# A change to a kernel

A Trainium2 kernel in raw Bass. Each change is traced through the code before it is run; then its result is given, and at the end why.

## The inputs

From the reference program:

~~~python
kernel_name = 'mk_adaln_ffn_d2_seqx_r4_87d449'
~~~

The reference program's inputs, by name, type and shape:

~~~text
x: float32 [64, 64, 1024]
cond_128: float32 [64, 128]
fside_S_0: float32 [64]
L0_cond_weight: float32 [64, 16, 9]
L0_cond_c_weight: float32 [64, 128]
L0_ffn_weight: float32 [1024, 1024]
L1_cond_W0: float32 [128, 128]
L1_cond_b0: float32 [128]
L1_cond_W1: float32 [128, 128]
L1_cond_b1: float32 [128]
L1_cond_W2: float32 [128, 8]
L1_cond_b2: float32 [8]
L1_cond_weight: float32 [8, 64, 64, 1]
L1_cond_bias_k: float32 [8, 64]
L1_ffn_W: float32 [1024, 1024]
L1_ffn_b: float32 [1024]
L1_ffn_A: float32 [1024, 32]
L1_ffn_Bmat: float32 [32, 1024]
L1_ffn_LiMEs: float32 [8, 32]
~~~

## The kernel

This version passes the check below. Parts that the changes do not touch are left out, as marked.

~~~python
from contextlib import ExitStack
import numpy as np
import concourse.bass as bass
from concourse import mybir
F32 = mybir.dt.float32
F16 = mybir.dt.float16
BF16 = mybir.dt.bfloat16
U32 = mybir.dt.uint32
I32 = mybir.dt.int32
ALU = mybir.AluOpType
ACT = mybir.ActivationFunctionType
AX = mybir.AxisListType
P = 128
B, CH, L = 64, 64, 1024
GRP, CG = 4, 16
TAPS = 9
PH = 8
MB = L // PH
MW = MB + 1
NT = B // 2
NL = L // P
HALF = L // 2
NK, HID = 8, 128
R, E = 32, 8
ZR = R + E
NTOK = B * CH
NANCH = NTOK // 2
NJ = NANCH // P
ZW = 64 + ZR
QMAX = 127.0
MAGIC = 12582912.0
EXPMASK = 0x7F800000
TOP = 13
RING = 6
# ... lines 35 to 37 left out
W_ABS, W_BOUND, W_SPLIT = 3, 11, 13
# ... lines 39 to 45 left out
def program(nc, x, x_phases, conv_taps, pack, w_rows, w_q, mix_w, w_b, b_ffn, out):
    ctx = ExitStack()
    with ctx:
        ctx.enter_context(nc.allow_non_contiguous_dma(reason="small weights"))
        def sb(name, shape, dt):
            return ctx.enter_context(nc.sbuf_tensor(name, shape, dt))
        sems = {}
        def sem(name):
            if name not in sems:
                sems[name] = ctx.enter_context(nc.semaphore(name))
            return sems[name]
        def wait(eng, name, val):
            if val > 0:
                eng.wait_ge(sem(name), val)
        ffn_wT = sb("ffn_wT", [P, 2, NL, L], F16)
        wq_nat = ffn_wT[:, :, :, :].rearrange("p a c l -> p (a c l)").bitcast(F32)
        ring = sb("ring", [P, RING, L], F32)
        ring_flat = ring[:, :, :].rearrange("p s l -> p (s l)")
        x2_cols = ring_flat.bitcast(F16).rearrange("p (s h c t) -> p s h c t", s=RING, h=2, c=NL)
        kw = ring_flat[0:NK, 2 * L:6 * L]
        wqT = sb("wqT", [P, PH, L], BF16)
# ... lines 67 to 69 left out
        zT = sb("zT", [P, NTOK], F32)
# ... lines 71 to 76 left out
        yqT = sb("yqT", [P, PH, P], BF16)
        f16 = sb("f16", [P, L], F16)
        x1 = sb("x1", [P, 2, L], F32)
        wst = sb("wst", [P, 2, L], F32)
        wsc_b = sb("wsc_b", [P, L], F32)
        bias_b = sb("bias_b", [P, L], F32)
        wsum_b = sb("wsum_b", [P, L], F32)
        row_bias = sb("row_bias", [P, L], F32)
        b_rank = row_bias[0:R, :]
        ident = sb("ident", [P, P], F32)
# ... lines 87 to 92 stand in the diff
        kw_flat = sb("kw_flat", [P, 256], F32)
        ybias = sb("ybias", [P, B, GRP], F32)
        agg_b = sb("agg_b", [B, CH], F32)
        mixb_col = sb("mixb_col", [P, NT], F32)
        h0 = sb("h0", [HID, B], F32)
        h1 = sb("h1", [HID, B], F32)
        att = sb("att", [B, NK], F32)
# ... lines 100 to 107 stand in the diff
        z_w = sb("z_w", [P, NL, ZW], F16)
        z_col = sb("z_col", [P, 1], F32)
        scal = sb("scal", [P, 1], F32)
# ... lines 111 to 121 left out
        rowmax = sb("rowmax", [P, 8], F32)
        chanmax = sb("chanmax", [8, CG], F32)
# ... lines 124 to 130 stand in the diff
        bound = sb("bound", [P, 2], F32)
        t_up = sb("t_up", [P, 4], F32)
        t_down = sb("t_down", [P, NT], F32)
        unscale = sb("unscale", [P, NT], F32)
        z_lo = sb("z_lo", [ZR, P], F32)
        gate_w = sb("gate_w", [ZR, 2 * E], F32)
        limes_n = sb("limes_n", [E, R], F32)
        b_parts = sb("b_parts", [3 * R, L], F16)
# ... lines 139 to 143 left out
        gsm = sb("gsm", [P, 6, NJ], F32)
# ... lines 145 to 150 left out
        def bank(n, k=1):
            return ps[:, n * 512:(n + k) * 512]
        ps_conv, ps_mix, ps_tr, ps_small, ps_dense = bank(0, 2), bank(2, 2), bank(4), bank(5), bank(6, 2)
        ps_trb = ps_tr.bitcast(BF16)
        ps_g = bank(2, 4)
# ... lines 156 to 176 left out
        def _(sp):
# ... lines 178 to 206 left out
            sp.wait_ge(sem("mixT_zeroed"), 2)
            for h in range(2):
                for e in range(2):
                    sp.dma_start(mixT[e * CH:(e + 1) * CH, :, e * CH + 32 * h:e * CH + 32 * h + 32],
                                 agg_dram[h].rearrange("(t e) i o -> e i t o", e=2)[e]).then_inc(sem("mixT_loaded"), 16)
            sp.wait_ge(sem("agg_b_ready"), 1)
            sp.dma_start(aggb_dram.rearrange("(b o) -> b o", o=CH), agg_b[:, :]).then_inc(sem("agg_b_saved"), 16)
            sp.wait_ge(sem("agg_b_saved"), 16)
            sp.dma_start(zT[64:ZW, :], aggb_dram.rearrange("(a n) -> a n", a=1).to_broadcast([ZR, NTOK])).then_inc(sem("z_bias_loaded"), 16)
            sp.dma_start(mixb_col[:, :], aggb_dram.rearrange("(t p) -> p t", p=P)).then_inc(sem("mixb_col_loaded"), 16)
            def save_x1(t):
                wait(sp, "x1_ready", 2 * t + 2)
                sp.dma_start(x1_dram[t], x1[:, t % 2, :]).then_inc(sem(f"x1_saved{t % 2}"), 16)
            def save_x2(t):
# ... lines 221 to 232 stand in the diff
            def fetch_x1(n):
                t = ORDER[n]
                if n < 3:
                    sp.wait_ge(sem("conv_ready"), NT)
                elif n < 6:
                    sp.wait_ge(sem("x1_ready"), 2 * NT)
                elif n < NXB:
                    sp.wait_ge(sem("mix_ready"), 2 * NT)
                else:
                    sp.wait_ge(sem(f"xb_moved{n % NXB}"), 32 * (n // NXB))
                sp.wait_ge(sem(f"x1_saved{t % 2}"), 16 * (t // 2 + 1))
                sp.dma_start(xb(n), x1_dram[t]).then_inc(sem(f"xb_moved{n % NXB}"), 16)
# ... lines 245 to 251 left out
            for c in range(1, NT + 2):
# ... lines 253 to 264 left out
                if c == 2:
                    sp.dma_start(bias_b[:, :], b_ffn.rearrange("(a l) -> a l", a=1).to_broadcast([P, L])).then_inc(sem("bias_loaded"), 16)
# ... lines 267 to 271 left out
            for n in range(RING, NT):
                if n >= NXB:
                    fetch_x1(n)
                fetch_x2(n)
# ... lines 276 to 291 stand in the diff
                    last = mm(ps_mix[:, o * P:(o + 1) * P], wq_scale[:, o:o + 1].to_broadcast([P, P]), ident[:, :], start=True, stop=True)
                last.then_inc(sem("wsc_psum"), 1)
            def agg_weights(j):
# ... lines 295 to 299 left out
                for h in range(2):
                    o = 32 * h + 8 * j
                    last = mm(bank(3 + j % 2)[h * B:(h + 1) * B, :], attT[:, :], kw[:, o * CH:(o + 8) * CH], start=True, stop=True)
                last.then_inc(sem("agg_psum"), 1)
            def conv(t):
# ... lines 305 to 307 left out
                for g in range(GRP):
                    if g % 2 == 0:
                        wait(pe, "f_ready", 2 * t - 3 + g // 2)
                    o = ps_conv[:, g * 2 * MB:(g + 1) * 2 * MB]
# ... lines 312 to 325 stand in the diff
            def mix(t, h):
                if t == 0 and h == 0:
                    pe.wait_ge(sem("mixT_loaded"), 64)
                wait(pe, "x1_ready", 2 * t + 2)
                wait(pe, "lo_ready", 2 * t - 1 + h)
                for k in range(4):
                    ck = 4 * h + k
                    last = mm(ps_mix[:, ck * P:(ck + 1) * P], x1[:, t % 2, ck * P:(ck + 1) * P], mixT[:, t, :], start=True, stop=True)
                last.then_inc(sem("mix_ready"), 1)
            def int_product(t, h):
                wait(pe, "yqT_ready", t + 1)
# ... lines 337 to 343 stand in the diff
            def max_rows(t):
                wait(pe, "rowmax_ready", t + 1)
                wait(pe, "bound_ready", 2 * (t - 2) + 1)
# ... lines 347 to 354 stand in the diff
                    for k in range(NL):
# ... lines 356 to 373 stand in the diff
                        pe.wait_ge(sem("w_lo_ready"), NL)
                        pe.wait_ge(sem("wsum_ready"), 1)
                    if n == 1:
                        pe.wait_ge(sem("f_ready"), 2 * NT)
                    if n < RING:
                        pe.wait_ge(sem("lo_ready"), 2 * (KEPT + n) + 2)
                    else:
                        pe.wait_ge(sem(f"x2_moved{x2_slot(n)}"), 16 * (len(range(x2_slot(n), KEPT, RING)) + n // RING))
                    wait(pe, "folded", 2 * n - 3 + h)
                o = dense_bank(n, h)
                for k in range(lo, hi):
                    for i, (a, w) in enumerate(((0, 0), (0, 1), (1, 0))):
                        last = mm(o, x2_cols[:, x2_slot(n), a, k, :], ffn_wT[:, w, k, h * HALF:(h + 1) * HALF],
                                  start=k == 0 and i == 0, stop=k == NL - 1 and i == 2)
# ... lines 388 to 394 stand in the diff
            last.then_inc(sem("ctx_psum"), 1)
            mm(bank(2)[:, 0:B], pk[:, PACK["mw0"]], pk[:, PACK["condT"]], start=True, stop=True).then_inc(sem("mlp_psum"), 1)
            pe.wait_ge(sem("h_act"), 1)
# ... lines 398 to 435 stand in the diff
                    pe.wait_ge(sem("s_top_ready"), 1)
                    mm(ps_small[:, 300:305], s_top[:, 0:1].to_broadcast([5, P]), ident[0:5, 0:5], start=True, stop=True).then_inc(sem("s_top_psum"), 1)
# ... lines 438 to 443 stand in the diff
                    tr(ps_small[0:1, 160:288], w_max[:, :], ident[:, :]).then_inc(sem("w_top_psum"), 1)
                if c > 2:
                    tokens_out(c - 1)
                if c == W_BOUND:
                    pe.wait_ge(sem("bound_ready"), 2 * (c - 2) + 1)
                    pe.wait_ge(sem("w_top_ready"), 1)
                    mm(ps_small[:, 300:301], w_top[:, 0:1].to_broadcast([1, P]), ident[0:1, 0:1], start=True, stop=True).then_inc(sem("w_top_psum"), 1)
# ... lines 451 to 453 left out
                max_rows(c)
                int_product(c - 1, 1)
# ... lines 456 to 462 stand in the diff
                        last = mm(bank(6 + h), ones_f[:, :], wsum_b[:, h * HALF:(h + 1) * HALF], start=True, stop=True)
                    last.then_inc(sem("wsum_psum"), 1)
# ... lines 465 to 467 left out
            mix(NT - 2, 0)
            mix(NT - 2, 1)
# ... lines 470 to 496 stand in the diff
            dense(1, 1, 0, 2)
            pe.wait_ge(sem("g_top_ready"), 1)
            mm(ps_small[:, 128:130], g_top[:, 0:1].to_broadcast([2, P]), ident[0:2, 0:2], start=True, stop=True).then_inc(sem("g_top_psum"), 1)
# ... lines 500 to 503 left out
            for j in range(NJ):
                last = tr(ps_g[0:E, j * P:(j + 1) * P], gate[:, 7, j, :], ident[:, :])
            last.then_inc(sem("gateT_psum"), 1)
            dense(3, 0, 0, 5)
            for k in (3, 0, 1, 2):
                pe.wait_ge(sem("gateT_ready"), 2)
                mm(ps_g[0:R, k * 512:(k + 1) * 512], limes_n[:, :], gateT[k // 2][:, (k % 2) * 512:(k % 2 + 1) * 512],
# ... lines 511 to 520 left out
            def delta(n):
# ... lines 522 to 527 left out
                for h in range(2):
                    last = mm(delta_bank(n, h), z_parts[:, t * P:(t + 1) * P], b_parts[:, h * HALF:(h + 1) * HALF], start=True, stop=True)
# ... lines 530 to 548 left out
                    delta(n)
                    dense(n, 1, 2, 8)
# ... lines 551 to 564 stand in the diff
                  bank(3 + j % 2).rearrange("b (o i) -> b o i", o=8), ACT.Copy).then_inc(sem("agg_ready"), 1)
            def row_sums(t):
                wait(act, "x1_ready", 2 * t + 2)
                wait(act, "total_psum", t - 1)
                wait(act, "x1sum_ready", t)
                wait(act, "w_abs_ready", min(t + 2 - W_ABS, NL))
                A(abs_junk[:, :], x1[:, t % 2, :], ACT.Abs, accum_out=x1sum[:, t % 2:t % 2 + 1]).then_inc(sem("x1sum_ready"), 1)
            def tokens_sb(t):
                wait(act, "yqT_psum", t + 1)
                wait(act, "acc_ready", 2 * t)
                A(yqT[:, :, :].rearrange("m p (s c) -> m s p c", s=8),
                  ps_trb.rearrange("m (s p c) -> m s p c", s=8, p=PH), ACT.Copy).then_inc(sem("yqT_ready"), 1)
            def high(t, h):
                wait(act, "mix_ready", 2 * t + 1 + h)
# ... lines 579 to 585 stand in the diff
            def scale_rows(t):
                wait(act, "yinv_ready", t + 1)
                wait(act, "yq_ready", t)
                for s in range(8):
                    last = A(yv[:, s, :], yb[:, s, :], ACT.Copy, scale=yinv[:, s:s + 1])
                last.then_inc(sem("yv_ready"), 1)
            def w_abs(k):
                act.wait_ge(sem(f"w_loaded{k % 2}"), 16 * (k // 2 + 1))
                act.wait_ge(sem("x1sum_ready"), k + W_ABS - 1)
                A(abs_junk[:, :], wst[:, k % 2, :], ACT.Abs, accum_out=w_part[:, k:k + 1]).then_inc(sem("w_abs_ready"), 1)
            def w_high(k):
                act.wait_ge(sem("w_scale_ready"), 2)
                act.wait_ge(sem(f"w_loaded{k % 2}"), 16 * ((NL + k) // 2 + 1))
                A(ffn_wT[:, 0, k, :], wst[:, k % 2, :], ACT.Copy, scale=w_up[:, 0:1]).then_inc(sem("w_hi_ready"), 1)
            def token_bias(n):
# ... lines 601 to 605 left out
                A(row_bias[:, :], wsum_b[:, :], ACT.Copy, scale=mixb_col[:, t:t + 1]).then_inc(sem("row_bias_ready"), 1)
            def z_bias(k):
                if k == 0:
                    act.wait_ge(sem("z_bias_loaded"), 16)
                    act.wait_ge(sem("z_col_ready"), 1)
# ... lines 611 to 647 stand in the diff
            scale_rows(1)
            for c in range(2, NT):
                row_sums(c - 2)
                tokens_sb(c - 1)
                if c == 2:
                    act.wait_ge(sem("s_scale_ready"), 2)
                    act.wait_ge(sem("z_w_zeroed"), 1)
                    A(z_w[:, :, 0:R], pk[:, PACK["a"]].rearrange("p (k r) -> p k r", k=NL), ACT.Copy, scale=s_up[:, 1:2]).then_inc(sem("rank_hi_ready"), 1)
                    A(z_w[:, :, R:ZR], pk[:, PACK["w8"]].rearrange("p (k r) -> p k r", k=NL), ACT.Copy, scale=s_up[:, 0:1]).then_inc(sem("rank_hi_ready"), 1)
                high(c - 2, 0)
                high(c - 2, 1)
# ... lines 659 to 666 stand in the diff
                        A(b_parts[n * R:(n + 1) * R, :], b_rank, ACT.Copy, scale=s_up[0:R, 3:4]).then_inc(sem("rank_hi_ready"), 1)
                if 0 <= c - W_ABS < NL:
                    w_abs(c - W_ABS)
                if c == W_BOUND + 1:
                    act.wait_ge(sem("wsum_psum"), 1)
                    A(wsum_b[:, :], ps_dense, ACT.Copy).then_inc(sem("wsum_ready"), 1)
# ... lines 673 to 719 left out
            for h in range(2):
                act.wait_ge(sem("out_ready"), 2 * NT - 1 + h)
                act.dma_start(out_t[ORDER[NT - 1]][:, h * HALF:(h + 1) * HALF], xb(NT - 1)[:, h * HALF:(h + 1) * HALF]).then_inc(sem("last_saved"), 16)
# ... lines 723 to 725 left out
        @block.gpsimd
        def _(pool):
# ... lines 728 to 762 stand in the diff
                    wait(pool, f"x_loaded{t % 3}", 16 * (t // 3 + 1))
                    wait(pool, "mix_ready", 2 * t - 2)
                    wait(pool, "x1sum_ready", t - 1)
                    wait(pool, f"x1_saved{t % 2}", 16 * (t // 2))
                s = slice(h * HALF, (h + 1) * HALF)
                g.tensor_tensor(x1[:, t % 2, s], x_in[:, t % 3, s], f16[:, s], ALU.add).then_inc(sem("x1_ready"), 1)
            def w_acc(k):
                pool.wait_ge(sem(f"w_loaded{k % 2}"), 16 * (k // 2 + 1))
                if k == 0:
                    g.tensor_scalar(wsum_b[:, :], wst[:, 0, :], 0.0, None, ALU.add).then_inc(sem("w_acc_ready"), 1)
                else:
                    pool.wait_ge(sem("w_acc_ready"), k)
                    g.tensor_tensor(wsum_b[:, :], wsum_b[:, :], wst[:, k % 2, :], ALU.add).then_inc(sem("w_acc_ready"), 1)
# ... lines 776 to 804 left out
        def _(dve):
            v = nc.vector
            chain = [0]
            def link(ins):
# ... lines 809 to 829 stand in the diff
                                pk[:, PACK["fside"]].unsqueeze(2).to_broadcast([P, GRP, B]), ALU.add).then_inc(sem("ybias_ready"), 1)
                dve.wait_ge(sem("ybias_ready"), 1)
            def attention_logits():
                dve.wait_ge(sem("mlp_psum"), 3)
                v.tensor_tensor(att[:, :], bank(2)[0:B, 128:128 + NK], pk[0:B, PACK["mb2"]], ALU.add).then_inc(sem("att_logits_ready"), 1)
                dve.wait_ge(sem("att_logits_ready"), 1)
                v.tensor_reduce(att_s[:, 0:1], att[:, :], AX.X, ALU.max, negate=True).then_inc(sem("att_logits_ready"), 1)
            def attention():
                dve.wait_ge(sem("att_exp_ready"), 1)
                link(v.tensor_reduce(att_s[:, 1:2], att_e[:, :], AX.X, ALU.add))
                link(v.reciprocal(att_s[:, 2:3], att_s[:, 1:2]))
                v.tensor_scalar(att[:, :], att_e[:, :], att_s[:, 2:3], None, ALU.mult).then_inc(sem("att_ready"), 1)
# ... lines 842 to 866 left out
            def conv_bias(t):
                wait(dve, "conv_ready", t + 1)
                wait(dve, "yv_ready", t)
                v.tensor_tensor(yb[:, :, :].rearrange("p (b g) m -> p b g m", b=2), ps_conv.rearrange("p (g b m) -> p b g m", g=GRP, b=2),
                                ybias[:, 2 * t:2 * t + 2, :].unsqueeze(3).to_broadcast([P, 2, GRP, MB]), ALU.add).then_inc(sem("yb_ready"), 1)
            def row_max(t):
                wait(dve, "yb_ready", t + 1)
                wait(dve, "rowmaxT_ready", t)
                v.tensor_reduce(rowmax[:, :], yb[:, :, :], AX.X, ALU.max, apply_absolute_value=True).then_inc(sem("rowmax_ready"), 1)
            def chan_max(t):
                wait(dve, "rowmaxT_ready", t + 1)
                wait(dve, "max_psum", t)
                v.tensor_reduce(chanmax[:, :], ps_small[0:8, 0:P].rearrange("p (a c) -> p c a", a=PH), AX.X, ALU.max).then_inc(sem("chanmax_half"), 1)
                wait(dve, "chanmax_half", t + 1)
                v.tensor_copy(chanmax_rep[:, :, :], chanmax[:, :].unsqueeze(1).to_broadcast([8, PH, CG])).then_inc(sem("chanmax_ready"), 1)
# ... lines 882 to 888 stand in the diff
                wait(dve, "yv_ready", t)
                v.reciprocal(yinv[:, :], yscale[:, :]).then_inc(sem("yinv_ready"), 1)
            def rounded(t):
                wait(dve, "yv_ready", t + 1)
                wait(dve, "yqT_psum", t)
                v.tensor_scalar(yq[:, :, :].rearrange("p s m -> p (s m)"), yv[:, :, :].rearrange("p s m -> p (s m)"), MAGIC, -MAGIC,
                                ALU.add, ALU.add).then_inc(sem("yq_ready"), 1)
            def layer0(t, h):
# ... lines 897 to 900 left out
                wait(dve, "x1_ready", 2 * t + h - 1)
                s = slice(h * HALF, (h + 1) * HALF)
# ... lines 903 to 909 stand in the diff
                v.tensor_scalar(t_up[:, t % 4:t % 4 + 1].bitcast(I32), bound[:, 1:2].bitcast(I32), -1.0, float((254 + TOP) << 23), ALU.mult, ALU.add).then_inc(sem("t_ready"), 1)
                v.tensor_scalar(t_down[:, t:t + 1].bitcast(I32), bound[:, 1:2].bitcast(I32), float(-(TOP << 23)), None, ALU.add).then_inc(sem("t_ready"), 1)
            def low(t, h):
                wait(dve, "hi_ready", 2 * t + h + 1)
                v.scalar_tensor_tensor(x2_cols[:, t % RING, 1, 4 * h:4 * h + 4, :].rearrange("p k t -> p (k t)"), bank(2 + h),
# ... lines 915 to 929 stand in the diff
                t = ORDER[n]
# ... lines 931 to 973 stand in the diff
                    v.tensor_reduce(s_top[:, :], ps_small[0:5, 160:288], AX.X, ALU.max).then_inc(sem("s_top_ready"), 1)
                conv_bias(c)
                if c == 2:
                    small_scales()
                if c == W_BOUND:
                    dve.wait_ge(sem("w_top_psum"), 1)
                    v.tensor_reduce(w_top[:, :], ps_small[0:1, 160:288], AX.X, ALU.max).then_inc(sem("w_top_ready"), 1)
                tile_scale(c - 2)
                if c == W_BOUND:
                    dve.wait_ge(sem("w_top_psum"), 2)
                    link(v.tensor_scalar(w_exp[:, :], ps_small[:, 300:301], 1e-20, None, ALU.max))
                    link(v.tensor_scalar(w_exp[:, :].bitcast(U32), w_exp[:, :].bitcast(U32), EXPMASK, None, ALU.bitwise_and))
                    v.tensor_scalar(w_up[:, :].bitcast(I32), w_exp[:, :].bitcast(I32), -1.0, float((254 + TOP) << 23), ALU.mult, ALU.add).then_inc(sem("w_scale_ready"), 1)
                    v.tensor_scalar(w_down[:, :].bitcast(I32), w_exp[:, :].bitcast(I32), float(-(TOP << 23)), None, ALU.add).then_inc(sem("w_scale_ready"), 1)
                row_max(c)
# ... lines 989 to 997 left out
                    delta_weights()
# ... lines 999 to 1012 stand in the diff
            link(v.tensor_scalar(unscale[:, :], t_down[:, :], w_down[:, 0:1], None, ALU.mult))
            low(NT - 1, 0)
# ... lines 1015 to 1023 stand in the diff
            v.tensor_scalar(d_log, logits[:, :, 1, :], s_down[:, 1:2], None, ALU.mult).then_inc(sem("logits_read"), 1)
            dve.wait_ge(sem("bias_loaded"), 16)
            link(v.tensor_tensor(h_log, h_log, bias_b[:, 0:E].unsqueeze(1).to_broadcast([P, NJ, E]), ALU.add))
            v.tensor_reduce(gmx[:, 0:1], h_log, AX.XY, ALU.max, apply_absolute_value=True).then_inc(sem("gmax_ready"), 1)
            dve.wait_ge(sem("logits_read"), 1)
            v.tensor_reduce(gmx[:, 1:2], d_log, AX.XY, ALU.max, apply_absolute_value=True).then_inc(sem("gmax_ready"), 1)
            dve.wait_ge(sem("g_top_psum"), 1)
            v.tensor_reduce(g_top[:, :], ps_small[0:2, 0:P], AX.X, ALU.max).then_inc(sem("g_top_ready"), 1)
            fold(1, 0)
            dve.wait_ge(sem("g_top_psum"), 2)
            link(v.tensor_scalar(gmx[:, 4:6], ps_small[:, 128:130], 1e-6, None, ALU.max))
            link(v.reciprocal(gmx[:, 6:8], gmx[:, 4:6]))
            link(v.tensor_scalar(flat(h_log), flat(h_log), gmx[:, 6:7], 0.5, ALU.mult, ALU.mult))
# ... lines 1037 to 1044 left out
            for j in range(NJ):
                last = v.max(top8[:, j, :], pr[:, j, :])
# ... lines 1047 to 1132 left out
def kernel(**inputs):
# ... lines 1134 to 1164 left out
    for name, a in laid.items():
        a = _np.ascontiguousarray(a)
        arrays[f"in_{name}"] = a
        args.append(nc.dram_tensor(f"in_{name}", a.shape, _mybir.dt.from_np(a.dtype), kind="ExternalInput").ap())
    args.append(nc.dram_tensor("out", (B, CH, L), F32, kind="ExternalOutput").ap())
# ... lines 1170 to 1172 left out
~~~

## The check

Each version is built for the chip and then run in the instruction-level simulator with its race detector on. The run must end, and the outputs must be finite and agree with the reference within bounds. A version can fail by a data race, a semaphore race, a deadlock, NaN or inf, wrong values, a read of memory that it has not written, or a refusal by the build. The simulator fills memory that was never written with NaN and refuses most reads of bytes that still belong to an earlier tile. The race detector takes semaphore waits and drains, with what follows from them, as order. Queue order serves between TensorE's matmuls and transposes, except in the row-tile case below; on another engine it does not order a compute instruction's write after an earlier compute instruction's read, whatever the distance. It also counts as data races, when nothing orders them, two engines on one PSUM bank and 32-partition quadrant, reads included; two matmuls from different row tiles of one tiling mode into one bank and quadrant; and two Pool instructions in which different Q7 cores both read or both write the same 16 partitions, the cores being counted from each operand's start partition. A wait on an engine's compute instruction covers its earlier compute instructions. Most reads of SBUF or PSUM bytes last written under another tensor's name are refused, padding included.

## Change 1, to the kernel above

~~~diff
--- before.py
+++ after.py
@@ -87,6 +87,7 @@
         identb = sb("identb", [P, P], BF16)
         ones_f = sb("ones_f", [P, P], F32)
         ones16 = sb("ones16", [P, 1], F16)
+        ones_b = sb("ones_b", [P, P], BF16)
         conv_w = sb("conv_w", [P, GRP, 16 * CG], F32)
         pk = sb("pk", [P, PACK_W], F32)
         b_flat = sb("b_flat", [P, 256], F32)
@@ -100,8 +101,8 @@
         att_e = sb("att_e", [B, NK], F32)
         att_s = sb("att_s", [B, 4], F32)
         attT = sb("attT", [NK, B], F32)
-        chan_mask = sb("chan_mask", [P, CG], F32)
-        set_rows = sb("set_rows", [8, P], F32)
+        set_mask = sb("set_mask", [P, 8], F32)
+        neg_magic = sb("neg_magic", [P, 1], F32)
         wq_max = sb("wq_max", [P, NL], F32)
         wq_scale = sb("wq_scale", [P, NL], F32)
         wq_inv = sb("wq_inv", [P, NL], F32)
@@ -124,7 +125,7 @@
         chanmax_rep = sb("chanmax_rep", [8, PH, CG], F32)
         yscale = sb("yscale", [P, 8], F32)
         yinv = sb("yinv", [P, 8], F32)
-        tok_junk = sb("tok_junk", [P, CG], F32)
+        tok_junk = sb("tok_junk", [P, 8], F32)
         tok_scale = sb("tok_scale", [P, 4], F32)
         abs_junk = sb("abs_junk", [P, L], BF16)
         x1sum = sb("x1sum", [P, 2], F32)
@@ -221,12 +222,10 @@
                 wait(sp, "lo_ready", 2 * t + 2)
                 sp.dma_start(x2_dram[t], ring[:, t % RING, :]).then_inc(sem(f"x2_moved{t % RING}"), 16)
             def load_w(j):
-                if j < 2:
-                    sp.wait_ge(sem("wqT_psum"), NL)
-                elif j < NL + 2:
+                if 2 <= j < NL + 2:
                     sp.wait_ge(sem("w_abs_ready"), j - 1)
                     sp.wait_ge(sem("w_acc_ready"), j - 1)
-                else:
+                elif j >= NL + 2:
                     sp.wait_ge(sem("w_lo_ready"), j - 1 - NL)
                 k = j % NL
                 sp.dma_start(wst[:, j % 2, :], w_rows[k * P:(k + 1) * P, :]).then_inc(sem(f"w_loaded{j % 2}"), 16)
@@ -276,16 +275,16 @@
         @block.tensor
         def _(pe):
             mm, tr = nc.tensor.matmul, nc.tensor.transpose
-            def wq_transposed(o):
+            def wq_transposed(o, h):
                 pe.wait_ge(sem("wq_rounded"), o + 1)
-                if o >= 2:
-                    pe.wait_ge(sem("wqT_ready"), o - 1)
-                q = wst[:, o % 2, 0:HALF].bitcast(BF16).rearrange("p (m e) -> p e m", e=PH)
-                for p in range(PH):
-                    last = tr(bank(6 + o % 2).bitcast(BF16)[:, p * P:(p + 1) * P], q[:, p, :], identb[:, :])
+                if o >= 1:
+                    pe.wait_ge(sem("wqT_ready"), 2 * o - 1 + h)
+                q = wq_nat[:, o * L:(o + 1) * L].rearrange("p (m e) -> p e m", e=PH)
+                for p in range(4):
+                    last = tr(bank(6 + h)[:, p * P:(p + 1) * P], q[:, 4 * h + p, :], ident[:, :])
                 last.then_inc(sem("wqT_psum"), 1)
             def wq_scales_out():
-                pe.wait_ge(sem("wq_inv_ready"), NL)
+                pe.wait_ge(sem("wq_rounded"), NL)
                 pe.wait_ge(sem("agg_ready"), 4)
                 pe.wait_ge(sem("agg_b_ready"), 1)
                 for o in range(NL):
@@ -312,14 +311,17 @@
                     mm(o, conv_w[:, g, P:2 * P], xp[:, g, :, 0:MB], start=True, stop=False)
                     last = mm(o, conv_w[:, g, 0:P], xp[:, g, :, 1:MW], start=False, stop=True)
                 last.then_inc(sem("conv_ready"), 1)
+            def z_done(c):
+                return max(2 * ((c - 2) // 2), 0)
             def row_total(t):
                 wait(pe, "x1sum_ready", t + 1)
                 wait(pe, "yinv_ready", min(t + 2, NT))
-                mm(ps_small[:, 384:385], ones_f[:, :], x1sum[:, t % 2:t % 2 + 1], start=True, stop=True).then_inc(sem("total_psum"), 1)
+                top = x1sum[:, t % 2:t % 2 + 1].bitcast(BF16)[:, 1:2]
+                mm(ps_small[:, 140:141], ones_b[:, :], top, start=True, stop=True).then_inc(sem("total_psum"), 1)
             def tokens_out(t):
                 wait(pe, "yq_ready", t + 1)
                 wait(pe, "yqT_ready", t)
-                wait(pe, "z_ready", t - 1)
+                wait(pe, "z_ready", z_done(t + 1))
                 for s in range(8):
                     last = tr(ps_trb[:, s * P:(s + 1) * P], yq[:, s, :], identb[:, :])
                 last.then_inc(sem("yqT_psum"), 1)
@@ -337,7 +339,7 @@
                 wait(pe, "yb_ready", min(t + 2, NT))
                 wait(pe, "f_ready", 2 * t - 1 + h)
                 if t == 0:
-                    pe.wait_ge(sem("wqT_ready"), 4 * h + 4)
+                    pe.wait_ge(sem("wqT_ready"), 8 * h + 8)
                 for p in range(PH):
                     last = mm(acc_bank(h), yqT[:, p, :], wqT[:, p, h * HALF:(h + 1) * HALF], start=p == 0, stop=p == PH - 1)
                 last.then_inc(sem("acc_ready"), 1)
@@ -347,8 +349,7 @@
                 tr(ps_small[0:8, 0:P], rowmax[:, :], ident[:, :]).then_inc(sem("rowmaxT_ready"), 1)
             def max_back(t):
                 wait(pe, "chanmax_ready", t + 1)
-                mm(ps_small[:, 128:136], chanmax_rep[:, :, :].rearrange("p a c -> p (a c)"), ident[0:8, 0:8], start=True, stop=True)
-                mm(ps_small[:, 144:144 + CG], set_rows[:, :], chanmax[:, :], start=True, stop=True).then_inc(sem("max_psum"), 1)
+                tr(ps_small[:, 128:136], chanmax_rep[:, :, :].rearrange("p a c -> p (a c)"), ident[0:8, 0:8]).then_inc(sem("max_psum"), 1)
             def z_bias_sums():
                 pe.wait_ge(sem("z_w_ready"), 1)
                 for n, c in ((0, 0), (1, 64)):
@@ -356,18 +357,27 @@
                         last = mm(bank(6)[64:ZW, 0:1], z_w[:, k, c:c + ZR], ones16[:, 0:1],
                                   start=n == 0 and k == 0, stop=n == 1 and k == NL - 1)
                 last.then_inc(sem("z_col_psum"), 1)
-            def rank(t):
-                wait(pe, "lo_ready", 2 * t + 2)
+            def rank_pair(t):
+                wait(pe, "lo_ready", 2 * t + 4)
                 wait(pe, "z_ready", t)
-                wait(pe, "yqT_ready", min(t + 2, NT))
+                wait(pe, "yqT_ready", min(t + 3, NT))
                 if t == 0:
                     pe.wait_ge(sem("z_w_ready"), 1)
+                s = t % RING
                 for k in range(NL):
-                    mm(ps_tr[0:ZW, 0:P], z_w[:, k, :], x2_cols[:, t % RING, 0, k, :], start=k == 0, stop=False, skip_group_check=True)
+                    mm(ps_tr[0:ZW, 0:2 * P], z_w[:, k, :], x2_cols[:, s:s + 2, 0, k, :], start=k == 0, stop=False, skip_group_check=True)
                 for k in range(NL):
-                    last = mm(ps_tr[0:ZR, 0:P], z_w[:, k, 0:ZR], x2_cols[:, t % RING, 1, k, :],
+                    last = mm(ps_tr[0:ZR, 0:2 * P], z_w[:, k, 0:ZR], x2_cols[:, s:s + 2, 1, k, :],
                               start=False, stop=k == NL - 1, skip_group_check=True)
                 last.then_inc(sem("z_psum"), 1)
+            anchors = zT.rearrange("p (j a e) -> p j a e", a=P, e=2)
+            def logits_out(j):
+                wait(pe, "z_ready", 2 * j + 2)
+                if j == 0:
+                    pe.wait_ge(sem("gate_w_ready"), 1)
+                    pe.wait_ge(sem("limesT_ready"), 1)
+                o = 256 + j * 2 * E
+                return mm(ps_small[:, o:o + 2 * E], anchors[0:ZR, j, :, 1], gate_w[:, :], start=True, stop=True)
             def dense(n, h, lo=0, hi=NL):
                 if lo == 0:
                     if n == 0 and h == 0:
@@ -388,7 +398,7 @@
                 if hi == NL:
                     last.then_inc(sem("dense_ready"), 1)
             pe.wait_ge(sem("pack1_loaded"), 16)
-            pe.wait_ge(sem("ident_ready"), 3)
+            pe.wait_ge(sem("ident_ready"), 2)
             for g in range(GRP):
                 last = mm(ps_small[:, 128 + g * B:128 + (g + 1) * B], pk[:, PACK["w_ctx"]][:, g * P:(g + 1) * P],
                           pk[:, PACK["condT"]], start=True, stop=True)
@@ -398,38 +408,52 @@
             mm(bank(2)[:, 64:64 + B], pk[:, PACK["mw1"]], h0[:, :], start=True, stop=True).then_inc(sem("mlp_psum"), 1)
             pe.wait_ge(sem("h_act"), 2)
             mm(bank(2)[0:B, 128:128 + NK], h1[:, :], pk[:, PACK["mw2"]], start=True, stop=True).then_inc(sem("mlp_psum"), 1)
-            wq_transposed(0)
+            wq_transposed(0, 0)
+            wq_transposed(0, 1)
+            pe.wait_ge(sem("att_ready"), 1)
+            tr(bank(2)[0:NK, 192:192 + B], att[:, :], ident[0:B, 0:B]).then_inc(sem("mlp_psum"), 1)
+            wq_transposed(1, 0)
+            wq_transposed(1, 1)
             pe.wait_ge(sem("conv_w_loaded"), 16)
             conv(0)
-            pe.wait_ge(sem("att_ready"), 1)
-            tr(bank(2)[0:NK, 192:192 + B], att[:, :], ident[0:B, 0:B]).then_inc(sem("mlp_psum"), 1)
-            wq_transposed(1)
+            wq_transposed(2, 0)
+            wq_transposed(2, 1)
             agg_weights(0)
             agg_weights(1)
             pe.wait_ge(sem("pack2_loaded"), 16)
             mm(bank(2)[0:B, 256:256 + CH], attT[:, :], pk[0:NK, PACK["mixb"]], start=True, stop=True).then_inc(sem("agg_b_psum"), 1)
             tr(bank(2)[0:R, 384:384 + E], pk[0:E, PACK["limes"]], ident[0:E, 0:E]).then_inc(sem("limesT_psum"), 1)
-            wq_transposed(2)
+            max_rows(0)
             agg_weights(2)
             agg_weights(3)
-            max_rows(0)
-            wq_transposed(3)
+            wq_transposed(3, 0)
+            wq_transposed(3, 1)
             max_back(0)
-            wq_transposed(4)
             conv(1)
-            wq_transposed(5)
+            wq_transposed(4, 0)
+            wq_transposed(4, 1)
+            wq_transposed(5, 0)
+            wq_transposed(5, 1)
+            wq_transposed(6, 0)
+            wq_transposed(6, 1)
             pe.wait_ge(sem("agg_ready"), 4)
             tokens_out(0)
-            wq_transposed(6)
+            wq_scales_out()
+            wq_transposed(7, 0)
+            wq_transposed(7, 1)
+            max_rows(1)
             int_product(0, 0)
-            wq_scales_out()
-            wq_transposed(7)
-            max_rows(1)
+            max_back(1)
             int_product(0, 1)
-            max_back(1)
             pe.wait_ge(sem("s_max_ready"), 5)
             pe.wait_ge(sem("yinv_ready"), 2)
             tr(ps_small[0:5, 160:288], s_max[:, :], ident[:, :]).then_inc(sem("s_top_psum"), 1)
+            logits_at = {c: [] for c in range(W_BOUND + 1, NT)}
+            j = 0
+            for c in logits_at:
+                while 2 * j + 2 <= z_done(c - 1) and len(logits_at[c]) < 2:
+                    logits_at[c].append(j)
+                    j += 1
             for c in range(2, NT):
                 conv(c)
                 if c == 2:
@@ -438,6 +462,10 @@
                 if c == 2:
                     tokens_out(c - 1)
                     pe.wait_ge(sem("s_scale_ready"), 1)
+                if c > W_BOUND:
+                    wait(pe, "yinv_ready", c)
+                    for j in logits_at[c]:
+                        logits_out(j)
                 row_total(c - 2)
                 if c == W_BOUND:
                     pe.wait_ge(sem("w_max_ready"), 1)
@@ -456,7 +484,8 @@
                 max_back(c)
                 if c == 2:
                     z_bias_sums()
-                rank(c - 2)
+                if c % 2 == 1:
+                    rank_pair(c - 3)
                 if c == W_BOUND:
                     pe.wait_ge(sem("w_acc_ready"), NL)
                     for h in range(2):
@@ -470,27 +499,17 @@
             dense(0, 0, 5, 8)
             int_product(NT - 1, 0)
             int_product(NT - 1, 1)
-            rank(NT - 2)
             dense(0, 1, 0, 4)
             row_total(NT - 1)
             mix(NT - 1, 0)
             mix(NT - 1, 1)
             dense(0, 1, 4, 8)
             dense(1, 0, 0, 2)
-            anchors = zT.rearrange("p (j a e) -> p j a e", a=P, e=2)
-            def logits_out(js):
-                for j in js:
-                    last = mm(ps_g[:, j * 2 * E:(j + 1) * 2 * E], anchors[0:ZR, j, :, 1], gate_w[:, :], start=True, stop=True)
-                return last
-            pe.wait_ge(sem("z_ready"), NT - 2)
-            pe.wait_ge(sem("lo_ready"), 2 * NT)
-            pe.wait_ge(sem("gate_w_ready"), 1)
-            pe.wait_ge(sem("limesT_ready"), 1)
-            logits_out(range(NJ - 1))
-            rank(NT - 1)
+            pe.wait_ge(sem("bound_ready"), 2 * NT - 1)
+            logits_out(NJ - 2)
+            rank_pair(NT - 2)
             dense(1, 0, 2, 5)
-            pe.wait_ge(sem("z_ready"), NT)
-            logits_out(range(NJ - 1, NJ)).then_inc(sem("logits_psum"), 1)
+            logits_out(NJ - 1).then_inc(sem("logits_psum"), 1)
             dense(1, 0, 5, 8)
             pe.wait_ge(sem("gmax_ready"), 2)
             tr(ps_small[0:2, 0:P], gmx[:, 0:2], ident[:, :]).then_inc(sem("g_top_psum"), 1)
@@ -551,14 +570,11 @@
         @block.scalar
         def _(act):
             A = nc.scalar.activation
-            def wq_times(o):
-                act.wait_ge(sem("wq_inv_ready"), o + 1)
-                if o >= 2:
-                    act.wait_ge(sem("wq_rounded"), o - 1)
-                A(ring[:, o % 2, :], wq_nat[:, o * L:(o + 1) * L], ACT.Copy, scale=wq_inv[:, o:o + 1]).then_inc(sem("wq_times_act"), 1)
             def wq_out(o):
-                act.wait_ge(sem("wqT_psum"), o + 1)
-                A(wqT[:, :, o * P:(o + 1) * P], bank(6 + o % 2).bitcast(BF16).rearrange("p (e c) -> p e c", e=PH), ACT.Copy).then_inc(sem("wqT_ready"), 1)
+                for h in range(2):
+                    act.wait_ge(sem("wqT_psum"), 2 * o + h + 1)
+                    A(wqT[:, 4 * h:4 * h + 4, o * P:(o + 1) * P], bank(6 + h).rearrange("p (e c) -> p e c", e=4),
+                      ACT.Identity, bias=neg_magic[:, 0:1]).then_inc(sem("wqT_ready"), 1)
             def agg_out(j):
                 act.wait_ge(sem("agg_psum"), j + 1)
                 A(agg[:, :, 8 * j:8 * j + 8].rearrange("b i o -> b o i"),
@@ -579,7 +595,7 @@
                 if h == 0:
                     wait(act, "t_ready", 2 * t + 2)
                     if t >= RING:
-                        act.wait_ge(sem("z_psum"), t - RING + 1)
+                        act.wait_ge(sem("z_psum"), (t - RING) // 2 + 1)
                         act.wait_ge(sem(f"x2_moved{t % RING}"), 16 * (t // RING))
                 A(x2_cols[:, t % RING, 0, 4 * h:4 * h + 4, :].rearrange("p c t -> p (c t)"), bank(2 + h),
                   ACT.Copy, scale=t_up[:, t % 4:t % 4 + 1]).then_inc(sem("hi_ready"), 1)
@@ -611,37 +627,34 @@
                 cols = zT[64:ZW, k * 1024:(k + 1) * 1024]
                 A(cols, cols, ACT.Copy, scale=z_col[64:ZW, :]).then_inc(sem("z_bias_ready"), 1)
             mb01 = pk[:, PACK["mb01"]]
-            wq_times(0)
             act.wait_ge(sem("mlp_psum"), 1)
             A(h0[:, :], bank(2)[:, 0:B], ACT.Gelu, bias=mb01[:, 0:1]).then_inc(sem("h_act"), 1)
             act.wait_ge(sem("mlp_psum"), 2)
             A(h1[:, :], bank(2)[:, 64:64 + B], ACT.Gelu, bias=mb01[:, 1:2]).then_inc(sem("h_act"), 1)
             act.wait_ge(sem("att_logits_ready"), 2)
             A(att_e[:, :], att[:, :], ACT.Exp, bias=att_s[:, 0:1]).then_inc(sem("att_exp_ready"), 1)
+            act.wait_ge(sem("magic_ready"), 1)
             wq_out(0)
-            wq_times(2)
             act.wait_ge(sem("mlp_psum"), 4)
             A(attT[:, :], bank(2)[0:NK, 192:192 + B], ACT.Copy).then_inc(sem("attT_ready"), 1)
             wq_out(1)
+            wq_out(2)
             agg_out(0)
             agg_out(1)
             act.wait_ge(sem("limesT_psum"), 1)
             act.wait_ge(sem("gate_w_zeroed"), 1)
             A(gate_w[0:R, E:2 * E], bank(2)[0:R, 384:384 + E], ACT.Copy).then_inc(sem("limesT_ready"), 1)
-            wq_out(2)
             agg_out(2)
             agg_out(3)
             act.wait_ge(sem("agg_ready"), 4)
             for h in range(2):
                 act.dma_start(agg_dram[h], agg[h * B:(h + 1) * B]).then_inc(sem("agg_saved"), 16)
-            wq_times(4)
+            wq_out(3)
             scale_rows(0)
-            wq_out(3)
             wq_out(4)
-            wq_times(6)
             wq_out(5)
+            wq_out(6)
             tokens_sb(0)
-            wq_out(6)
             act.wait_ge(sem("wsc_psum"), 1)
             A(wsc_b[:, :], ps_mix, ACT.Copy).then_inc(sem("wsc_ready"), 1)
             wq_out(7)
@@ -659,8 +672,8 @@
                 if c == 2:
                     act.wait_ge(sem("z_col_psum"), 1)
                     A(z_col[64:ZW, :], bank(6)[64:ZW, 0:1], ACT.Copy).then_inc(sem("z_col_ready"), 1)
-                if c < 6:
-                    z_bias(c - 2)
+                if 3 <= c < 7:
+                    z_bias(c - 3)
                 if c == 7:
                     act.wait_ge(sem("b_loaded"), 16)
                     for n in (0, 2):
@@ -728,35 +741,22 @@
             g = nc.gpsimd
             g.memset(ident[:, :], 0.0).then_inc(sem("ident_zero"), 1)
             g.memset(identb[:, :], 0.0).then_inc(sem("ident_zero"), 1)
-            g.memset(set_rows[:, :], 1.0).then_inc(sem("ident_zero"), 1)
-            pool.wait_ge(sem("ident_zero"), 3)
+            pool.wait_ge(sem("ident_zero"), 2)
             for m in (ident, identb):
                 g.affine_select(out=m[:, :], in_=m[:, :], compare_op=ALU.not_equal, fill=1.0, base=0,
                                 pattern=[[-1, P]], channel_multiplier=1).then_inc(sem("ident_ready"), 1)
-            g.affine_select(out=set_rows[:, :], in_=set_rows[:, :], compare_op=ALU.is_ge, fill=0.0, base=0,
-                            pattern=[[1, P]], channel_multiplier=-CG).then_inc(sem("set_rows_half"), 1)
-            pool.wait_ge(sem("set_rows_half"), 1)
-            g.affine_select(out=set_rows[:, :], in_=set_rows[:, :], compare_op=ALU.is_ge, fill=0.0, base=CG - 1,
-                            pattern=[[-1, P]], channel_multiplier=CG).then_inc(sem("ident_ready"), 1)
-            def wq_times(o):
-                pool.wait_ge(sem("wq_inv_ready"), o + 1)
-                if o >= 2:
-                    pool.wait_ge(sem("wq_rounded"), o - 1)
-                g.tensor_scalar(ring[:, o % 2, :], wq_nat[:, o * L:(o + 1) * L], wq_inv[:, o:o + 1], None, ALU.mult).then_inc(sem("wq_times_pool"), 1)
+            g.memset(neg_magic[:, :], -MAGIC).then_inc(sem("magic_ready"), 1)
             def mixT_zero(e):
                 g.memset(mixT[e * CH:(e + 1) * CH, :, (1 - e) * CH:(2 - e) * CH], 0.0).then_inc(sem("mixT_zeroed"), 1)
             g.memset(ones_f[:, :], 1.0)
             g.memset(ones16[:, :], 1.0)
-            wq_times(1)
+            g.memset(ones_b[:, :], 1.0)
             g.memset(z_w[:, :, :], 0.0).then_inc(sem("z_w_zeroed"), 1)
-            wq_times(3)
-            pool.wait_ge(sem("wq_times_pool"), 2)
+            pool.wait_ge(sem("z_w_zeroed"), 1)
             mixT_zero(1)
             pool.wait_ge(sem("mixT_zeroed"), 1)
             mixT_zero(0)
             pool.wait_ge(sem("mixT_zeroed"), 2)
-            wq_times(5)
-            wq_times(7)
             def add_layer0(t, h):
                 wait(pool, "f_ready", 2 * t + h + 1)
                 if h == 0:
@@ -809,21 +809,21 @@
                 chain[0] += 1
                 ins.then_inc(sem("vector_chain"), 1)
                 dve.wait_ge(sem("vector_chain"), chain[0])
-            dve.wait_ge(sem("ident_ready"), 3)
+            dve.wait_ge(sem("ident_ready"), 2)
             v.memset(gate_w[:, :], 0.0).then_inc(sem("gate_w_zeroed"), 1)
             dve.wait_ge(sem("gate_w_zeroed"), 1)
             v.tensor_copy(gate_w[R:ZR, 0:E], ident[R:ZR, R:ZR]).then_inc(sem("gate_w_ready"), 1)
-            v.tensor_reduce(chan_mask[:, :], ident[:, :].rearrange("p (s c) -> p c s", c=CG), AX.X, ALU.add).then_inc(sem("masks_ready"), 1)
-            def wq_maxima(o):
-                dve.wait_ge(sem(f"wq_loaded{o}"), 16)
-                link(v.tensor_reduce(wq_max[:, o:o + 1], wq_nat[:, o * L:(o + 1) * L], AX.X, ALU.max, apply_absolute_value=True))
-                link(v.tensor_scalar(wq_scale[:, o:o + 1], wq_max[:, o:o + 1], 1.0 / QMAX, 1e-30, ALU.mult, ALU.max))
-                v.reciprocal(wq_inv[:, o:o + 1], wq_scale[:, o:o + 1]).then_inc(sem("wq_inv_ready"), 1)
+            v.tensor_reduce(set_mask[:, :], ident[:, :].rearrange("p (s c) -> p s c", c=CG), AX.X, ALU.add).then_inc(sem("masks_ready"), 1)
+            def wq_maxima(o, n=1):
+                for k in range(o, o + n):
+                    dve.wait_ge(sem(f"wq_loaded{k}"), 16)
+                link(v.tensor_reduce(wq_max[:, o:o + n], wq_nat[:, o * L:(o + n) * L].rearrange("p (n l) -> p n l", n=n), AX.X, ALU.max,
+                                     apply_absolute_value=True))
+                link(v.tensor_scalar(wq_scale[:, o:o + n], wq_max[:, o:o + n], 1.0 / QMAX, 1e-30, ALU.mult, ALU.max))
+                link(v.reciprocal(wq_inv[:, o:o + n], wq_scale[:, o:o + n]))
             def wq_round(o):
-                dve.wait_ge(sem("wq_times_act" if o % 2 == 0 else "wq_times_pool"), o // 2 + 1)
-                if o >= 2:
-                    dve.wait_ge(sem("wqT_psum"), o - 1)
-                v.tensor_scalar(wst[:, o % 2, 0:HALF].bitcast(BF16), ring[:, o % 2, :], MAGIC, -MAGIC, ALU.add, ALU.add).then_inc(sem("wq_rounded"), 1)
+                s = wq_nat[:, o * L:(o + 1) * L]
+                v.tensor_scalar(s, s, wq_inv[:, o:o + 1], MAGIC, ALU.mult, ALU.add).then_inc(sem("wq_rounded"), 1)
             def channel_bias():
                 dve.wait_ge(sem("ctx_psum"), 1)
                 v.tensor_tensor(ybias[:, :, :].rearrange("p b g -> p g b"), ps_small[:, 128:128 + GRP * B].rearrange("p (g b) -> p g b", g=GRP),
@@ -882,7 +882,7 @@
             def scales(t):
                 wait(dve, "max_psum", t + 1)
                 v.tensor_scalar(yscale[:, :], ps_small[:, 128:136], 1.0 / QMAX, 1e-30, ALU.mult, ALU.max).then_inc(sem("yscale_ready"), 1)
-                v.tensor_tensor_reduce(tok_junk[:, :], ps_small[:, 144:144 + CG], chan_mask[:, :], scale=1.0 / QMAX, scalar=0.0,
+                v.tensor_tensor_reduce(tok_junk[:, :], ps_small[:, 128:136], set_mask[:, :], scale=1.0 / QMAX, scalar=0.0,
                                        op0=ALU.mult, op1=ALU.add, accum_out=tok_scale[:, t % 4:t % 4 + 1]).then_inc(sem("tok_scale_ready"), 1)
                 wait(dve, "yscale_ready", t + 1)
                 wait(dve, "tok_scale_ready", t + 1)
@@ -903,7 +903,7 @@
                 v.scalar_tensor_tensor(f16[:, s], acc_bank(h), tok_scale[:, t % 4:t % 4 + 1], wsc_b[:, s], ALU.mult, ALU.mult).then_inc(sem("f_ready"), 1)
             def tile_scale(t):
                 wait(dve, "total_psum", t + 1)
-                v.tensor_scalar(bound[:, 0:1], ps_small[:, 384:385], scal[:, 0:1], 1e-20, ALU.mult, ALU.max).then_inc(sem("bound_ready"), 1)
+                v.tensor_scalar(bound[:, 0:1], ps_small[:, 140:141], scal[:, 0:1], 1e-20, ALU.mult, ALU.max).then_inc(sem("bound_ready"), 1)
                 wait(dve, "bound_ready", 2 * t + 1)
                 v.tensor_scalar(bound[:, 1:2].bitcast(U32), bound[:, 0:1].bitcast(U32), EXPMASK, None, ALU.bitwise_and).then_inc(sem("bound_ready"), 1)
                 wait(dve, "bound_ready", 2 * t + 2)
@@ -915,15 +915,17 @@
                                        t_up[:, t % 4:t % 4 + 1], x2_cols[:, t % RING, 0, 4 * h:4 * h + 4, :].rearrange("p k t -> p (k t)"),
                                        ALU.mult, ALU.subtract).then_inc(sem("lo_ready"), 1)
             def rank_out(t):
-                wait(dve, "z_psum", t + 1)
-                wait(dve, "t_ready", 2 * t + 2)
-                wait(dve, "z_bias_ready", t // 8 + 1)
-                cols = slice(t * P, (t + 1) * P)
-                v.scalar_tensor_tensor(z_lo[:, :], ps_tr[64:ZW, 0:P], t_down[64:ZW, t:t + 1], zT[64:ZW, cols],
-                                       ALU.mult, ALU.add).then_inc(sem("z_lo_ready"), 1)
-                wait(dve, "z_lo_ready", t + 1)
-                v.scalar_tensor_tensor(zT[0:ZR, cols], ps_tr[0:ZR, 0:P], t_down[0:ZR, t:t + 1],
-                                       z_lo[:, :], ALU.mult, ALU.add).then_inc(sem("z_ready"), 1)
+                for i in range(2):
+                    wait(dve, "z_psum", t // 2 + 1)
+                    wait(dve, "t_ready", 2 * t + 4)
+                    wait(dve, "z_bias_ready", t // 8 + 1)
+                    wait(dve, "z_ready", t + i)
+                    cols = slice((t + i) * P, (t + i + 1) * P)
+                    v.scalar_tensor_tensor(z_lo[:, :], ps_tr[64:ZW, i * P:(i + 1) * P], t_down[64:ZW, t + i:t + i + 1], zT[64:ZW, cols],
+                                           ALU.mult, ALU.add).then_inc(sem("z_lo_ready"), 1)
+                    wait(dve, "z_lo_ready", t + i + 1)
+                    v.scalar_tensor_tensor(zT[0:ZR, cols], ps_tr[0:ZR, i * P:(i + 1) * P], t_down[0:ZR, t + i:t + i + 1],
+                                           z_lo[:, :], ALU.mult, ALU.add).then_inc(sem("z_ready"), 1)
             def fold(n, h):
                 dve.wait_ge(sem("dense_ready"), 2 * n + h + 1)
                 dve.wait_ge(sem("xb_fixed"), n + 1)
@@ -931,43 +933,43 @@
                 buf = xb(n)[:, h * HALF:(h + 1) * HALF]
                 v.scalar_tensor_tensor(buf, dense_bank(n, h), unscale[:, t:t + 1], buf, ALU.mult, ALU.add).then_inc(sem("folded"), 1)
             wq_maxima(0)
+            wq_round(0)
+            wq_maxima(1)
+            wq_round(1)
             channel_bias()
-            wq_maxima(1)
             attention_logits()
-            wq_round(0)
+            wq_maxima(2)
             attention()
-            wq_maxima(2)
-            wq_round(1)
+            wq_round(2)
+            wq_maxima(3)
+            wq_round(3)
             conv_bias(0)
             row_max(0)
-            wq_maxima(3)
-            wq_round(2)
+            wq_maxima(4)
+            dve.wait_ge(sem("masks_ready"), 1)
             chan_max(0)
-            wq_maxima(4)
-            wq_round(3)
-            dve.wait_ge(sem("masks_ready"), 1)
+            wq_round(4)
+            wq_maxima(5)
             scales(0)
-            wq_maxima(5)
-            wq_round(4)
+            wq_round(5)
+            wq_maxima(6)
+            wq_round(6)
+            conv_bias(1)
+            rounded(0)
+            wq_maxima(7)
+            wq_round(7)
+            row_max(1)
             dve.wait_ge(sem("agg_b_psum"), 1)
             dve.wait_ge(sem("limesT_ready"), 1)
             v.tensor_copy(agg_b[:, :], bank(2)[0:B, 256:256 + CH]).then_inc(sem("agg_b_ready"), 1)
-            wq_maxima(6)
-            rounded(0)
-            wq_round(5)
-            wq_maxima(7)
-            wq_round(6)
-            conv_bias(1)
-            row_max(1)
-            wq_round(7)
             small_maxima()
             chan_max(1)
             scales(1)
             layer0(0, 0)
             layer0(0, 1)
             for c in range(2, NT):
-                if c >= 3:
-                    rank_out(c - 3)
+                if c >= 4 and c % 2 == 0:
+                    rank_out(c - 4)
                 rounded(c - 1)
                 if c == 2:
                     dve.wait_ge(sem("s_top_psum"), 1)
@@ -999,14 +1001,13 @@
                 if c == W_BOUND - 1:
                     dve.wait_ge(sem("w_abs_ready"), NL)
                     v.tensor_reduce(w_max[:, :], w_part[:, :], AX.X, ALU.max).then_inc(sem("w_max_ready"), 1)
-            rank_out(NT - 3)
+            rank_out(NT - 4)
             rounded(NT - 1)
             tile_scale(NT - 2)
             low(NT - 2, 0)
             low(NT - 2, 1)
             layer0(NT - 1, 0)
             layer0(NT - 1, 1)
-            rank_out(NT - 2)
             tile_scale(NT - 1)
             dve.wait_ge(sem("t_ready"), 2 * NT)
             dve.wait_ge(sem("w_scale_ready"), 2)
@@ -1015,9 +1016,9 @@
             low(NT - 1, 1)
             fold(0, 0)
             fold(0, 1)
-            rank_out(NT - 1)
+            rank_out(NT - 2)
             dve.wait_ge(sem("logits_psum"), 1)
-            logits = ps_g[:, 0:NJ * 2 * E].rearrange("p (j w e) -> p j w e", w=2, e=E)
+            logits = ps_small[:, 256:512].rearrange("p (j w e) -> p j w e", w=2, e=E)
             h_log, d_log, lg, ex, pr, mk, wt, gt = (gate[:, n] for n in range(8))
             flat = lambda a: a.rearrange("p j e -> p (j e)")
             link(v.tensor_scalar(h_log, logits[:, :, 0, :], s_down[:, 0:1], None, ALU.mult))
~~~

### Trace

1. Hunks in order.
 - Tensors: `ones_b`, `set_mask`, `neg_magic` added; `chan_mask`, `set_rows` dropped; `tok_junk` becomes 8 wide. SBUF shrinks slightly.
 - `load_w`: j<2 loses its `wqT_psum` wait.
 - `wq_transposed(o, h)`: fp32 transposes from `wq_nat` into bank 6+h; `wq_scales_out` waits `wq_rounded`.
 - `row_total`: bf16 operands, column 140 of bank 5; `tokens_out` waits `z_done`.
 - `int_product` waits 8h+8; `max_back` becomes one transpose.
 - `rank_pair` replaces `rank`; `logits_out(j)` goes to bank 5, columns 256 to 511.
 - PE prologue, loop and tail are reordered.
 - ACT: `wq_out` in halves, prologue, `high` wait, `z_bias` one trip later.
 - Pool: set rows and `wq_times` removed; new memsets.
 - DVE: masks, `wq_maxima`, `wq_round`, scales, `rank_out` in pairs, order, `logits` view.

2. Weight rounding. `wq_round` writes `s` in place, `s*wq_inv + MAGIC`. Its `wq_inv` and the reduction that read `s` are both closed by `link`. The source is fp32 in `ffn_wT`'s bytes: 2·8·1024 fp16 = 8192 fp32 = 8·L, so o=7 ends exactly at the end. The transpose input `q[:, 4*h+p, :]` is [128,128], step 8, fp32 with fp32 `ident`; four outputs fill 512 columns, one bank. `wq_out` adds `neg_magic` in fp32, so integers up to 127 come out and bf16 holds them exactly. Values agree with the old two-step form.

3. Banks 6 and 7: does a transpose overwrite an unread half? The wait is `2*o - 1 + h`. For o=1: 1 and 2, the two halves of `wq_out(0)`. For o=7: 13 and 14, those of `wq_out(6)`. Each names exactly the previous reader of that bank. `int_product(0,h)` waits 8 and 16, that is o=0..3 and o=0..7. `z_bias_sums` writes bank 6 after the wait for 16. Closed.

4. Deadlock in the prologue. PE order with its suppliers:
 - `wq_transposed(0,*)` needs round 0, behind DMA and `ident_ready` 2. `att_ready` follows `attention_logits` (mlp 3, already issued) and ACT's exp, which precedes ACT's `wq_out(0)`.
 - o=1 needs `wq_out(0)`; o=2 needs `wq_out(1)`, behind `attT` (mlp 4, issued).
 - `max_rows(0)` needs `row_max(0)`, behind `conv_bias(0)`; conv(0) is earlier on PE.
 - o=3 needs `wq_out(2)`, before `agg_out(0)` on ACT.
 - `max_back(0)` needs `chan_max(0)`, which needs `rowmaxT_ready`.
 - o=4 needs `wq_out(3)`, behind `agg_out(3)`; its matmuls are earlier. o=5 needs `wq_out(4)`, behind `scale_rows(0)`, behind `scales(0)`, behind `max_psum` 1: issued.
 - o=6 needs `wq_out(5)` and round 6, both before `conv_bias(1)`. `tokens_out(0)` needs `rounded(0)`, after `conv_bias(1)`; conv(1) is earlier on PE.
 - `wq_scales_out` needs `wq_rounded` 8 and `agg_b_ready`; DVE reaches both after `row_max(1)`, which asks only for `rowmaxT_ready` 1.
 - o=7 needs `wq_out(6)`, before `tokens_sb(0)`. `max_rows(1)` follows `row_max(1)`; `max_back(1)` follows `chan_max(1)`; `int_product(0,1)` needs `wq_out(7)`, after `wsc_psum`, already issued.
 No cycle among the printed lines. `small_maxima` is left out.

5. Pool. `ident_ready` is incremented twice and waiters ask 2. `mixT_zero(1)` starts at partition 64, so different cores serve those partitions than in the `z_w` memset; `pool.wait_ge(sem("z_w_zeroed"), 1)` stands between, and it covers the earlier memsets too. `neg_magic` has its own `magic_ready` before `wq_out(0)`. Does anything publish `ones_b`? `row_total(0)` waits `x1sum_ready` 1, from ACT, which waited `x1_ready` 2, a later Pool instruction. A wait on a compute instruction covers an engine's earlier compute ones, so the memset is ordered.

6. `row_total`. `x1sum[:, t%2:t%2+1].bitcast(BF16)[:, 1:2]` is the high half, a truncation below 1%. The bound may fall slightly, so scaled values could pass 2^14 by under 1%; with TOP=13 that remains far under fp16's 65504, and `low` takes the remainder against the same `t_up`. Column 140 lies clear of 128:136 and 160:288.

7. Token scale. `set_mask[p,s]` sums `ident` over 16 columns: 1 where p//16 == s. The transpose gives column s, partition p as `chanmax[s, p%16]`. The product summed is `chanmax[p//16, p%16]`, what the old mask pair picked. Only one PSUM input is used. `masks_ready` is waited before `scales(0)`.

8. `rank_pair`. First at c=3, t=0: slots 0 and 1, `lo_ready` 4 (low(1) at c=3), `yqT_ready` 3 (tokens_sb(2)). Middle c=9, t=6: slots 0, 1 again. Last loop c=31, t=28: slots 4, 5; then t=30, slots 0, 1. s is even, so s+2 ≤ 6. The output, 104 partitions by 256 fp32, is 1 KiB of bank 4. The first matmul's start clears all four quadrants; the 40-row second part adds on written columns, as the Trainium skill's PSUM page has accumulation.
 Does `tokens_out` overwrite an unread pair? At c=4 it waits `z_done(4)` = 2, given by `rank_out(0)` at DVE c=4 ahead of `rounded(3)`. At c=5 it waits 2 and the next pair is issued later. The final `tokens_out(31)` waits 30, from `rank_out(28)` before `rounded(31)`. Closed.
 `high(6)` and `high(7)` wait `z_psum` 1, `high(8)` 2: the pairs that read those slots.

9. `rank_out`: `z_lo` is rewritten for i=1 after `z_ready` t+1, which the i=0 reader increments. Bias: t even keeps t and t+1 in one group of 8; `z_bias(0)` runs at ACT c=3, the first read is at c=4. Counts reach 32.

10. `logits_out`: does bank 5 collide with DVE? In the loop it follows `wait(pe, "yinv_ready", c)`, so `scales(c-1)` and all earlier DVE reads, w_top's at c=11 included, are done; the next read, `tile_scale(c-2)`, needs `row_total` issued after the logits. In the tail `row_total(31)` follows `x1sum_ready` 32, through `layer0(31)`, which stands after `tile_scale(30)`. Then `bound_ready` 2·NT−1 closes `tile_scale(31)`'s read before j=14.
 Placement: c=12 takes j 0,1; c=13 2,3; c=14 4; c=15 5; then 17, 19, ... 31 take 6 to 13. j=14 and 15 are in the tail: all 16. j=13 asks `z_ready` 28, reached at DVE c=30. j=15 asks 32, from `rank_out(30)` after `fold(0,1)`, whose dense was issued earlier; `xb_fixed`'s source is unseen.
 Before the logits, columns 256 to 511 are last used by others at c=11 (160:288 and 300). `g_top` writes bank 5 only after `gmax_ready` 2, behind `logits_read` and the linked h read.

11. `load_w(0)` and `load_w(1)`: `wst` held the old rounded weights; that use is gone, so no printed earlier accessor remains. `wq_inv_ready` and `wq_times_*` lose their increments, and every printed wait on them goes too.

12. The riskiest access is `logits_out` in the shared bank 5; `wait(pe, "yinv_ready", c)` and `bound_ready` 2·NT−1 close it. No fault follows from the printed lines. The forecast is a pass, with the left-out waits as the remaining doubt.

Verdict before the run: it passes the check (chance of passing: 83 in 100).

### Result

The version passed the check. It also gave the right result on a Trainium2 chip.

## Why change 1 passed

A near version failed with a data race:

~~~text
RaceCondition: Serialization hazard (Pool instruction with Q7 core 4 writing SBUF partitions 64-79 then Pool instruction with Q7 core 0 writing SBUF partitions 64-79): the earlier instruction is Pool instruction #14 and engine Pool is only synchronized with Pool instructions through #6 when the current instruction issues; two Q7 cores both reading, or both writing, the same 16 SBUF partitions at the same time can corrupt data and hang the Pool engine (seen on trn2 hardware). Make the Pool engine wait for the earlier instruction's completion before it issues the current one.
Earlier instruction:
[cut]
~~~

From that version to this one:

~~~diff
--- before.py
+++ after.py
@@ -753,4 +753,5 @@
             g.memset(ones_b[:, :], 1.0)
             g.memset(z_w[:, :, :], 0.0).then_inc(sem("z_w_zeroed"), 1)
+            pool.wait_ge(sem("z_w_zeroed"), 1)
             mixT_zero(1)
             pool.wait_ge(sem("mixT_zeroed"), 1)
~~~

The version holds most narrowly on Pool. The change deletes `wq_times` and with it `pool.wait_ge(sem("wq_times_pool"), 2)`, which stood between the `z_w` memset and `mixT_zero(1)`. The rule comes from the message and the check: two Pool instructions in which different Q7 cores both read or both write the same 16 partitions need a wait or an explicit drain between them, the cores being counted from the operand's start partition.

`g.memset(z_w[:, :, :], 0.0)` starts at partition 0, so core 4 writes partitions 64-79. `mixT_zero(1)` writes `mixT[e * CH:(e + 1) * CH, ...]` with e=1, which starts at 64, so core 0 writes 64-79. The added `pool.wait_ge(sem("z_w_zeroed"), 1)` makes Pool wait for the memset first, and it covers the `ones_f`, `ones16` and `ones_b` memsets too.

The near version lacks only that line. Its message reports core 4 then core 0 writing partitions 64-79. The printed part of the message names no tensor. #14 is likely the `z_w` memset. Pool was synchronized only through #6, which fits the last wait on `ident_zero`. The message says the hazard was seen on trn2 hardware; no chip run of the near version is shown.

The trace in hindsight. The forecast was right. Step 5 decided the risk the near run exposes: start partition 64, different cores, the `z_w_zeroed` wait between. Step 12 ranked `logits_out` as riskiest instead; its bank 5 ordering and the 16 logits placements in step 10 recount correctly.

Step 4 has false statements, all harmless. "DVE reaches both after `row_max(1)`": `wq_round(7)`, which gives `wq_rounded` 8, stands before `row_max(1)`; only `agg_b_ready` follows it. "`row_max(1)`, which asks only for `rowmaxT_ready` 1": it also waits `yb_ready` 2, from `conv_bias(1)`. "`wq_out(5)` and round 6, both before `conv_bias(1)`": only round 6 stands before it on DVE; `wq_out(5)` is on ACT, and no printed wait puts it before `conv_bias(1)`. It does not wait for `conv_bias(1)` either, so no cycle follows.

Steps 4 and 10 left `small_maxima` and the source of `xb_fixed` open; the pass shows that neither deadlocks or races in the simulator. The chip run gave the right result.

To carry over. When a change removes Pool work together with its waits, check each pair of Pool instructions left without a wait that covers the earlier one or an explicit drain between them: count Q7 cores from each operand's start partition, and see whether different cores both read or both write the same 16 partitions.
